# A change to a kernel

A Trainium2 kernel in Tile for eight cores. Each change is traced through the code before it is run; then its result is given, and at the end why.

## The inputs

From the reference program:

~~~python
kernel_name = 'mk_prb_d1_jaxref_r8_197b30'
_drawn_inputs = setup_float32
def setup_float32(seed: int=0):
    np.random.seed(seed)
    _w = jnp.asarray
    def _L0_attn_setup():
        import jax, jax.numpy as jnp
        import numpy as np
        import math
        HIDDEN = 128
        HEADS = 16
        HEAD_DIM = HIDDEN // HEADS
        key = jax.random.key(0)
        ks = jax.random.split(key, 7)
        B, S = (2, 256)
        scale = 1.0 / math.sqrt(HIDDEN)
        return {'x': jax.random.normal(ks[0], (B, S, HIDDEN), dtype=jnp.float32), 'Wq': jax.random.normal(ks[1], (HIDDEN, HIDDEN), dtype=jnp.float32) * scale, 'Wk': jax.random.normal(ks[2], (HIDDEN, HIDDEN), dtype=jnp.float32) * scale, 'Wv': jax.random.normal(ks[3], (HIDDEN, HIDDEN), dtype=jnp.float32) * scale, 'Wo': jax.random.normal(ks[4], (HIDDEN, HIDDEN), dtype=jnp.float32) * scale, 'quantum_phase': jax.random.normal(ks[5], (HEADS, HEAD_DIM), dtype=jnp.float32), 'quantum_amplitude': jnp.ones((HEADS, HEAD_DIM), dtype=jnp.float32)}
    _L0_attn_in = _L0_attn_setup()
    def _L0_ffn_setup():
        import jax, jax.numpy as jnp
        import numpy as np
        TOP_K = 2
        key = jax.random.key(0)
        k1, k2, k3, k4 = jax.random.split(key, 4)
        B, S, H, F, E = (2, 256, 128, 352, 8)
        hidden_states = jax.random.normal(k1, (B, S, H), dtype=jnp.float32)
        wqkv = jax.random.normal(k2, (3 * E, H), dtype=jnp.float32) * 0.02
        w1 = jax.random.normal(k3, (E, 2 * F, H), dtype=jnp.float32) * 0.02
        w2 = jax.random.normal(k4, (E, H, F), dtype=jnp.float32) * 0.02
        return {'hidden_states': hidden_states, 'wqkv': wqkv, 'w1': w1, 'w2': w2}
    _L0_ffn_in = _L0_ffn_setup()
    _d = {'L0_attn_x': _L0_attn_in['x'], 'L0_attn_Wq': _L0_attn_in['Wq'], 'L0_attn_Wk': _L0_attn_in['Wk'], 'L0_attn_Wv': _L0_attn_in['Wv'], 'L0_attn_Wo': _L0_attn_in['Wo'], 'L0_attn_quantum_phase': _L0_attn_in['quantum_phase'], 'L0_attn_quantum_amplitude': _L0_attn_in['quantum_amplitude'], 'L0_ffn_wqkv': _L0_ffn_in['wqkv'], 'L0_ffn_w1': _L0_ffn_in['w1'], 'L0_ffn_w2': _L0_ffn_in['w2']}
    _x0 = _d['L0_attn_x']
    _d['L0_attn_x'] = jax.random.normal(jax.random.fold_in(jax.random.key(0), 1), (1, 2048, 128), dtype=_x0.dtype)
    del _x0
    return _d
def setup_float32(seed=0):
    import zlib
    import numpy as np
    out = dict(_drawn_inputs(seed))
    spreads = {'L0_attn_quantum_amplitude': (1.0, 0.6)}
    factors = {'L0_attn_Wq': 3.564,
     'L0_attn_Wk': 3.18,
     'L0_attn_quantum_phase': 3.175,
     'L0_ffn_wqkv': 8.0,
     'L0_ffn_w1': 8.0,
     'L0_ffn_w2': 8.0}
    for name, (base, spread) in spreads.items():
        noise = np.random.default_rng([zlib.crc32(name.encode()), seed]).standard_normal(out[name].shape)
        drawn = base * np.exp(spread * noise) if base else spread * noise
        out[name] = jnp.asarray(drawn.astype(out[name].dtype))
    for name, factor in factors.items():
        out[name] = (out[name] * factor).astype(out[name].dtype)
    return out
def setup_inputs():
    return {k: jnp.asarray(v).astype(jnp.bfloat16) for k, v in setup_float32(0).items()}
~~~

## The kernel

This version passes the check below.

~~~python
import contextlib
import math
import numpy as np
import ml_dtypes
import concourse.bass as bass
import concourse.tile as tile
from concourse import mybir
F32 = mybir.dt.float32
F16 = mybir.dt.float16
BF = mybir.dt.bfloat16
I32 = mybir.dt.int32
OP = mybir.AluOpType
AF = mybir.ActivationFunctionType
AX = mybir.AxisListType
CORES = ("core_a", "core_b", "hbm")
ALL = [list(range(8))]
S = 2048
T = 16
OFF = 72.0
MS = 64.0
def input_shard_spec():
    return {
        "L0_attn_Wq": (None, CORES),
        "L0_attn_Wk": (None, CORES),
        "L0_attn_Wv": (None, CORES),
        "L0_attn_quantum_phase": (CORES, None),
        "L0_attn_quantum_amplitude": (CORES, None),
        "L0_ffn_w1": (CORES, None, None),
        "L0_ffn_w2": (CORES, None, None),
    }
NB, NP = 8, 8
def bc(ap, axis, n):
    a = ap.unsqueeze(axis)
    shape = list(a.shape)
    shape[axis] = n
    return a.to_broadcast(shape)
def kernel(tc: tile.TileContext, ins: dict, outs: list) -> None:
    nc = tc.nc
    x = ins["L0_attn_x"]
    out = outs[0]
    w1, w2, wqkv = ins["L0_ffn_w1"], ins["L0_ffn_w2"], ins["L0_ffn_wqkv"]
    Wo = ins["L0_attn_Wo"]
    tok = (np.arange(128)[:, None] * T + np.arange(T)[None, :]).astype(np.float64)
    ang = 2 * np.pi * tok / S
    sel_np = np.zeros((128, 36))
    for g in range(4):
        for d in range(9):
            sel_np[32 * g + d, 9 * (g % 2) + d] = 2.0 ** -14 if d < 8 else 1.0
            sel_np[32 * g + d, 18 + 9 * (g % 2) + d] = 1.0
    tri_np = np.broadcast_to(np.tril(np.ones((8, 8)), -1).reshape(1, 64), (128, 64))
    c32_np = np.concatenate([np.cos(ang), np.sin(ang), np.eye(128), tri_np], 1).astype(np.float32)
    sh = np.zeros((128, 128))
    sh[(np.arange(128) + 1) % 128, np.arange(128)] = 1.0
    c16_np = np.concatenate([
        np.eye(128).astype(ml_dtypes.bfloat16).view(np.uint16),
        (np.eye(128) - 1.0 / 128).astype(ml_dtypes.bfloat16).view(np.uint16),
        np.eye(128).astype(np.float16).view(np.uint16),
        sh.astype(np.float16).view(np.uint16),
        sel_np.astype(ml_dtypes.bfloat16).view(np.uint16)], 1).view(ml_dtypes.bfloat16)
    d32 = nc.inline_tensor(c32_np, name="c_f32")
    d16 = nc.inline_tensor(c16_np, name="c_b16")
    ET = mybir.EngineType
    with contextlib.ExitStack() as es:
        P = es.enter_context(tc.sbuf_pool(name="main", bufs=1))
        WK = es.enter_context(tc.sbuf_pool(name="work", bufs=2))
        PS = es.enter_context(tc.psum_pool(name="psS", bufs=2))
        PA = es.enter_context(tc.psum_pool(name="psA", bufs=1))
        PM = es.enter_context(tc.psum_pool(name="psM", bufs=1))
        PF = es.enter_context(tc.psum_pool(name="psF", bufs=2))
        es.enter_context(tc.manual_schedule(engines={ET.PE, ET.Activation, ET.DVE, ET.SP, ET.Pool}))
        def misc(shape, dt):
            return PM.tile(shape, dt, name="m", tag="m")
        def fbank(shape, dt):
            return PF.tile(shape, dt, name="f", tag="f")
        def warm(n, dst=None):
            if dst is None:
                dst = fbank([128, 512], F32)[:]
            while n > 0:
                w = min(n, 512)
                nc.tensor.matmul(dst[:, 0:w], lhsT=c16[:, 0:128], rhs=(xs[:, 0:4, :].rearrange("p t c -> p (t c)"))[:, 0:w], start=True, stop=True)
                n -= w
        acc = PA.tile([128, 2, 256], F32, name="acc")
        acc2 = acc[:].rearrange("p b c -> p (b c)")
        xs = P.tile([128, T, 128], BF, name="xs")
        xv = x.rearrange("o (p t) h -> (o p) t h", t=T)
        ph = P.tile([128, 16], BF, name="ph")
        am = P.tile([128, 16], BF, name="am")
        c16 = P.tile([128, 548], BF, name="c16")
        c32 = P.tile([128, 224], F32, name="c32")
        wn = P.tile([128, 3, 16], BF, name="wn")
        nc.scalar.dma_start(out=c16[:, 0:256], in_=d16[:, 0:256])
        nc.gpsimd.dma_start(out=ph[:], in_=ins["L0_attn_quantum_phase"].rearrange("h d -> (h d)").partition_broadcast(128))
        nc.scalar.dma_start(out=am[:], in_=ins["L0_attn_quantum_amplitude"].rearrange("h d -> (h d)").partition_broadcast(128))
        nc.scalar.preload_act_table(AF.Sin)
        for q in range(4):
            nc.sync.dma_start(out=xs[:, 4 * q:4 * q + 4, :], in_=xv[:, 4 * q:4 * q + 4, :])
        for i, n in enumerate(("q", "k", "v")):
            nc.gpsimd.dma_start(out=wn[:, i, :], in_=ins["L0_attn_W" + n][:, :])
        nc.sync.dma_start(out=c16[:, 256:548], in_=d16[:, 256:548])
        nc.sync.dma_start(out=c32[:], in_=d32[:])
        w1n = P.tile([88, 8, 128], BF, name="w1n")
        w2n = P.tile([128, 512], BF, name="w2n")
        nc.gpsimd.memset(w2n[:].bitcast(mybir.dt.uint32), 0)
        nc.sync.dma_start(out=w1n[:], in_=w1[0, :, :].rearrange("(c p) h -> p c h", p=88))
        wr = P.tile([24, 128], BF, name="wr")
        wo = P.tile([128, 128], BF, name="wo")
        pid = nc.sync.partition_id()
        nc.sync.dma_start(out=w2n[:, bass.ds((pid * 96) % 128, 352)], in_=w2[0, :, :])
        xo = P.tile([128, 2, 128], BF, name="xo")
        nc.sync.dma_start(out=xo[:], in_=xv[:, bass.ds(pid * 2, 2), :])
        idb, cmat, idh, shm = c16[:, 0:128], c16[:, 128:256], c16[:, 256:384].bitcast(F16), c16[:, 384:512].bitcast(F16)
        cs = c32[:, 0:32].rearrange("p (a t) -> p a t", a=2)
        sel, sel1 = c16[:, 512:530], c16[:, 530:548]
        idf, tri = c32[:, 32:160], c32[:, 160:224].rearrange("p (a b) -> p a b", a=8)
        KN = P.tile([128, T, 2, 32], F16, name="KN")
        QN = P.tile([128, T, 2, 2, 32], F16, name="QN")
        V = P.tile([128, T, 2, 32], F16, name="V")
        KS = P.tile([128, 2, 2, 32], F16, name="KS")
        WS = P.tile([128, 1216], BF, name="WS")
        U32 = mybir.dt.uint32
        flat = lambda t: t[:].rearrange("p t h d -> p (t h d)").bitcast(U32)
        nc.vector.memset(flat(KN), 0)
        nc.vector.memset(KN[:, :, :, 0:1], MS)
        nc.vector.memset(QN[:].rearrange("p t r h d -> p (t r h d)").bitcast(U32), 0)
        nc.vector.memset(KS[:].rearrange("p h g d -> p (h g d)").bitcast(U32), 0)
        avg = P.tile([128, 1], BF, name="avg")
        nc.gpsimd.memset(avg[:], 1.0 / 128)
        eps = P.tile([128, 1], F32, name="eps")
        nc.gpsimd.memset(eps[:], 1e-5)
        tix = P.tile([128, T, 2], I32, name="tix")
        nc.gpsimd.iota(tix[:], pattern=[[1, T], [0, 2]], base=0, channel_multiplier=0)
        nc.gpsimd.memset(flat(V), 0)
        nc.gpsimd.memset(V[:, :, :, 8:9], 2.0 ** -14)
        KB = P.tile([128, 2, T // 2, 128], F16, name="KB")
        nc.gpsimd.memset(KB[:].rearrange("p g j c -> p (g j c)").bitcast(U32), 0)
        KST = P.tile([128, 2, 128], F16, name="KST")
        nc.gpsimd.memset(KST[:].rearrange("p h c -> p (h c)").bitcast(U32), 0)
        nc.gpsimd.dma_start(out=wr[:], in_=wqkv[:, :])
        nc.gpsimd.dma_start(out=wo[:], in_=Wo[:, :])
        mo = P.tile([128, 4, 16], F32, name="mo")
        RND = 1.5 * 2.0 ** 23
        nc.vector.tensor_scalar(mo[:, 0, :], ph[:], 1.0 / (2 * math.pi), 0.25, OP.mult, OP.add)
        nc.vector.tensor_scalar(mo[:, 1, :], mo[:, 0, :], RND, -RND, OP.add, OP.add)
        nc.vector.tensor_tensor(mo[:, 2, :], mo[:, 0, :], mo[:, 1, :], OP.subtract)
        nc.scalar.activation(mo[:, 3, :], mo[:, 2, :], AF.Sin, scale=6.283185)
        nc.scalar.preload_act_table(AF.Sqrt)
        xT = P.tile([128, T, 128], BF, name="xT")
        xc2 = P.tile([128, T, 128], BF, name="xc2")
        kz = KN[:].rearrange("p t h d -> p (t h d)")
        for _ in range(4):
            nc.tensor.matmul(acc2, lhsT=kz[:, 0:128], rhs=kz[:, 0:512], start=True, stop=True)
        def xq(q):
            pt = (misc if q == 2 else fbank)([128, 4, 128], BF)
            for t in range(4):
                nc.tensor.transpose(pt[:, t, :], xs[:, 4 * q + t, :], idb)
            nc.vector.tensor_copy(xT[:, 4 * q:4 * q + 4, :], pt[:])
        def center(q):
            c = acc2 if q == 2 else PS.tile([128, 512], F32, name="cq", tag="s")[:]
            nc.tensor.matmul(c, lhsT=cmat, rhs=xT[:, 4 * q:4 * q + 4, :].rearrange("p t c -> p (t c)"), start=True, stop=True)
            nc.scalar.activation(xc2[:, 4 * q:4 * q + 4, :].rearrange("p t c -> p (t c)"), c, AF.Square)
        mod2 = P.tile([128, 2, 16], F32, name="mod2")
        wc = P.tile([128, 48], F16, name="wc")
        pj = []
        def proj(u):
            pj.append(fbank([128, 8, 64], F32))
            for t in range(8):
                nc.tensor.matmul(pj[u][:, t, 0:48], lhsT=xT[:, 8 * u + t, :], rhs=wc[:], start=True, stop=True)
        xq(0)
        xq(1)
        xq(2)
        for i, c in enumerate((8.0 ** -0.25, 2.0 ** -0.5)):
            nc.vector.scalar_tensor_tensor(mod2[:, i, :], mo[:, 3, :], c, am[:], OP.mult, OP.mult)
        center(0)
        center(1)
        psw = misc([128, 3, 16], F32)
        nc.tensor.matmul(psw[:].rearrange("p a b -> p (a b)"), lhsT=cmat, rhs=wn[:].rearrange("p a b -> p (a b)"), start=True, stop=True)
        nc.vector.tensor_tensor(wc[:, 0:32].rearrange("p (a b) -> p a b", a=2), psw[:, 0:2, :], bc(mod2[:, 0, :], 1, 2), OP.mult)
        nc.vector.tensor_tensor(wc[:, 32:48], psw[:, 2, :], mod2[:, 1, :], OP.mult)
        xq(3)
        center(2)
        proj(0)
        center(3)
        proj(1)
        pvar = misc([128, T], F32)
        for t in range(T):
            nc.tensor.matmul(pvar[:, t:t + 1], lhsT=xc2[:, t, :], rhs=avg[:], start=True, stop=True)
        wt = PS.tile([128, 2, 1024], BF, name="wt", tag="s")
        for c in range(8):
            nc.tensor.transpose(wt[:, 0, 88 * c:88 * c + 88], w1n[:, c, :], idb[0:88, 0:88])
        warm(2560, acc2)
        for c in range(4):
            nc.tensor.transpose(wt[:, 1, 128 * c:128 * c + 128], w2n[:, 128 * c:128 * c + 128], idb)
        n2 = P.tile([128, T, 2], F32, name="n2")
        nm = P.tile([128, 2], F32, name="nm")
        oh = P.tile([128, T, 2], F32, name="oh")
        sd = P.tile([128, T], F32, name="sd")
        rs = P.tile([128, T], F32, name="rs")
        ab = P.tile([128, 2, T], F32, name="ab")
        kv = P.tile([128, T, 32], F32, name="kv")
        ks = P.tile([128, T, 2, 8], F32, name="ks")
        kr = P.tile([128, 2, 8], F32, name="kr")
        oa = P.tile([128, 2, 2, T], F32, name="oa")
        ar = P.tile([128, 2, 2], F32, name="ar")
        for u in range(2):
            nc.vector.tensor_reduce(n2[:, 8 * u:8 * u + 8], pj[u][:, :, 16:32].rearrange("p t (h d) -> p t h d", h=2), AX.X, OP.max, apply_absolute_value=True)
        nc.vector.scalar_tensor_tensor(n2[:].bitcast(I32), n2[:].bitcast(I32), -16, tix[:], OP.bitwise_and, OP.bitwise_or)
        nc.vector.tensor_reduce(nm[:], n2[:].rearrange("p t h -> p h t"), AX.X, OP.max)
        for u in range(2):
            nc.scalar.copy(kv[:, 8 * u:8 * u + 8, :], pj[u][:, :, 16:48])
            if u == 0:
                nc.scalar.activation(sd[:], pvar[:], AF.Sqrt, bias=eps[:])
        nc.scalar.preload_act_table(AF.Exp)
        nc.vector.tensor_tensor(oh[:], n2[:], bc(nm[:], 1, T), OP.is_equal)
        for u in range(2):
            if u:
                nc.vector.reciprocal(rs[:], sd[:])
            nc.vector.tensor_tensor(ks[:, 8 * u:8 * u + 8], pj[u][:, :, 16:32].rearrange("p t (h d) -> p t h d", h=2), bc(oh[:, 8 * u:8 * u + 8], 3, 8), OP.mult)
        nc.vector.tensor_tensor(ab[:], cs, bc(rs[:], 1, 2), OP.mult)
        def rot(dst, c0, t0, t1, cs=(0, 1)):
            for u in range(2):
                lo, hi = max(t0, 8 * u), min(t1, 8 * u + 8)
                for a in cs:
                    if lo < hi:
                        nc.vector.tensor_tensor(dst[:, lo:hi, :, 1 + 8 * a:9 + 8 * a],
                                                pj[u][:, lo - 8 * u:hi - 8 * u, c0:c0 + 16].rearrange("p t (h d) -> p t h d", h=2),
                                                bc(bc(ab[:, a, lo:hi], 2, 2), 3, 8), OP.mult)
        nc.vector.tensor_reduce(kr[:], ks[:].rearrange("p t h d -> p h d t"), AX.X, OP.add)
        nc.gpsimd.tensor_tensor(oa[:], bc(ab[:], 1, 2), bc(oh[:].rearrange("p t h -> p h t"), 2, 2), OP.mult)
        rot(QN[:, :, 0], 0, 0, 4, (0,))
        nc.vector.tensor_reduce(ar[:], oa[:], AX.X, OP.add)
        rot(QN[:, :, 0], 0, 0, 4, (1,))
        KSd = KS[:].rearrange("p h g d -> p (h g d)")
        for h in range(2):
            nc.vector.tensor_tensor(KSd[:, 96 * h + 1:96 * h + 17].rearrange("p (a d) -> p a d", a=2), bc(kr[:, h], 1, 2), bc(ar[:, h], 2, 8), OP.mult)
        for a in range(2):
            nc.gpsimd.tensor_tensor(KN[:, :, :, 1 + 8 * a:9 + 8 * a], kv[:, :, 0:16].rearrange("p t (h d) -> p t h d", h=2), bc(bc(ab[:, a], 2, 2), 3, 8), OP.mult)
        vr = P.tile([128, T + 1, 16], F16, name="vr")
        nc.gpsimd.tensor_tensor(vr[:, 0:T, :], kv[:, :, 16:32], bc(rs[:], 2, 16), OP.mult)
        def qrep(t0, n):
            nc.vector.tensor_copy(QN[:, t0:t0 + n, 1], QN[:, t0:t0 + n, 0])
        def qxpose(dst, t0, n, eng):
            pt = misc([128, n, 128], F16)
            for t in range(n):
                src = QN[:, t0 + t] if isinstance(t0, int) else QN[:, bass.ds(t0 + t, 1)].rearrange("p o r h d -> p (o r) h d")
                nc.tensor.transpose(pt[:, t, :], src.rearrange("p r h d -> p (r h d)"), idh)
            eng(dst, pt[:])
        QT1, q2s = {}, {}
        def qt1(k):
            QT1[k] = WK.tile([128, 4, 128], F16, name="qt1", tag="qt1")
            qxpose(QT1[k][:], 4 * k, 4, nc.vector.tensor_copy)
        QT1[0] = WK.tile([128, 4, 128], F16, name="qt1", tag="qt1")
        nc.scalar.copy(WS[:, 0:704], wt[:, 0, 0:704])
        qxpose(QT1[0][:, 0:2], 0, 2, nc.scalar.copy)
        nc.scalar.copy(WS[:, 704:1216], wt[:, 1, 0:512])
        WA, WG = (P.tile([128, 8, 352], BF, name=n) for n in ("WA", "WG"))
        W2 = P.tile([128, 8, 512], BF, name="W2")
        def share(dst, src, pat="R p f -> S p R f"):
            with tc.collective(replica_groups=ALL, shared_outs=[dst], sems=1) as cc:
                (recv,) = cc.sems
                inc = cc.remote_dma_broadcast_einops(dst, src, remote_sem=recv, repeat=pat)
                cc.wait_inc(recv, inc, acquire=[dst])
        kst = acc2[0:64, 0:128].bitcast(F16)
        for h in range(2):
            nc.tensor.transpose(kst[:, 128 * h:128 * h + 128], KS[:, h].rearrange("p g d -> p (g d)"), idh)
        nc.vector.tensor_copy(KST[0:64].rearrange("p h c -> p (h c)"), kst)
        qrep(0, 4)
        KT = P.tile([128, 8, 128], F16, name="KT")
        def ktmake():
            pt = PS.tile([128, 2, 8, 128], F16, name="ktp", tag="s")
            for j in range(8):
                if j == 4:
                    submax_mm(0)
                nc.tensor.transpose(pt[:, j // 4, j % 4, :], KN[:, 2 * j:2 * j + 2, :, :].rearrange("p t h d -> p (t h d)"), idh)
            for j in range(2):
                nc.scalar.copy(KT[:, 4 * j:4 * j + 4, :], pt[:, j, 0:4, :])
        sub = {}
        def submax_mm(b):
            ps = misc([128, 2, 2, 128], F32)
            for t in range(2):
                nc.tensor.matmul(ps[:, t].rearrange("p h c -> p (h c)"), lhsT=QT1[b // 2][:, 2 * (b % 2) + t, :], rhs=KST[:].rearrange("p h c -> p (h c)"), start=True, stop=True)
            sub[b] = ps
        def submax(b):
            if b not in sub:
                submax_mm(b)
            ps = sub[b]
            sm = WK.tile([128, 2, 2], F32, name="sm", tag="sm")
            nc.vector.tensor_reduce(sm[:], ps[:], AX.X, OP.max)
            nc.vector.tensor_scalar(QN[:, 2 * b:2 * b + 2, :, :, 0], bc(sm[:], 2, 2), OFF, -1.0 / MS, OP.add, OP.mult)
        def q2make(b, n=2):
            q2 = WK.tile([128, 2 * n, 128], F16, name="qt2", tag=f"qt2{n}")
            qxpose(q2[:], 2 * b, 2 * n, nc.vector.tensor_copy)
            for j in range(n):
                q2s[b + j] = q2[:, 2 * j:2 * j + 2, :]
        ktmake()
        submax(0)
        warm(1536, acc2)
        q2make(0, 1)
        warm(768, acc2)
        with tc.collective(replica_groups=ALL, shared_outs=[WA[:], WG[:], W2[:]], sems=3) as cc:
            parts = [(WA, 0, 352), (WG, 352, 704), (W2, 704, 1216)]
            incs = [cc.remote_dma_broadcast_einops(w[:], WS[:, lo:hi], remote_sem=sem, repeat="R p f -> S p R f")
                    for sem, (w, lo, hi) in zip(cc.sems, parts)]
            for sem, inc, (w, _, _) in zip(cc.sems, incs, parts):
                cc.wait_inc(sem, inc, acquire=[w[:]])
        def kbmake(eng, j):
            for g in range(2):
                eng.tensor_copy(KB[32 * g:32 * g + 32, g, j:j + 4, :], KT[32 * g:32 * g + 32, j:j + 4, :])
        def vmake():
            psv = misc([128, 16], F32)
            nc.tensor.matmul(psv[:], lhsT=shm, rhs=vr[:, 0, :], start=True, stop=True)
            nc.vector.tensor_copy(vr[:, T, :], psv[:])
            for h in range(2):
                nc.gpsimd.tensor_tensor(V[:, :, h, 0:8], vr[:, 0:T, 8 * h:8 * h + 8], vr[:, 1:T + 1, 8 * h:8 * h + 8], OP.add)
            kbmake(nc.gpsimd, 0)
        wrT = P.tile([128, 24], F32, name="wrT")
        def wrmake():
            pt = misc([128, 24], BF)
            nc.tensor.transpose(pt[:], wr[:], idb[0:24, 0:24])
            nc.vector.tensor_copy(wrT[:], pt[:])
        xno = P.tile([128, 2, 128], F32, name="xno")
        xT32 = P.tile([128, 2, 128], F32, name="xT32")
        xTb = P.tile([128, 256], BF, name="xTb")
        mx = P.tile([128, 2, 24], F32, name="mx")
        pe = P.tile([128, 2, 8, 8], F32, name="pe")
        pm = P.tile([128, 2, 8], F32, name="pm")
        den = P.tile([128, 2, 8], F32, name="den")
        lg = P.tile([128, 2, 8], F32, name="lg")
        rk = P.tile([128, 2, 8, 8], F32, name="rk")
        rq = P.tile([128, 2, 8, 8], F32, name="rq")
        mk = P.tile([128, 2, 8], F32, name="mk")
        top = P.tile([128, 2], F32, name="top")
        cden = P.tile([128, 2], F32, name="cden")
        cw = P.tile([128, 2, 8], F32, name="cw")
        so = P.tile([128, 2, 6], F32, name="so")
        ma = P.tile([128, 2, 2], F32, name="ma")
        ro = P.tile([128, 2], F32, name="ro")
        mhalf = P.tile([128, 2], F32, name="mhalf")
        nc.gpsimd.memset(mhalf[:], -0.5)
        def own_st():
            for t in range(2):
                nc.vector.bn_stats(so[:, t, :], xo[:, t, :])
            for t in range(2):
                nc.vector.bn_aggr(ma[:, t, :], so[:, t, :])
            nc.gpsimd.tensor_scalar(ro[:], ma[:, :, 1], 1e-5, None, OP.add)
            nc.gpsimd.tensor_tensor(ro[:], ro[:], mhalf[:], OP.pow)
        def own_xn():
            for t in range(2):
                nc.vector.tensor_scalar(xno[:, t, :], xo[:, t, :], ma[:, t, 0:1], ro[:, t:t + 1], OP.subtract, OP.mult)
        def own_xT():
            pt = misc([128, 2, 128], F32)
            for t in range(2):
                nc.tensor.transpose(pt[:, t, :], xno[:, t, :], idf)
            nc.vector.tensor_copy(xT32[:], pt[:])
            nc.vector.tensor_copy(xTb[:], xT32[:].rearrange("p t c -> p (t c)"))
        def router1():
            pr = misc([128, 2, 24], F32)
            for t in range(2):
                nc.tensor.matmul(pr[:, t, :], lhsT=xT32[:, t, :], rhs=wrT[:], start=True, stop=True)
            nc.vector.tensor_copy(mx[:], pr[:])
            nc.gpsimd.tensor_tensor(pe[:], bc(mx[:, :, 0:8], 3, 8), bc(mx[:, :, 8:16], 2, 8), OP.mult)
        def router2():
            nc.vector.tensor_reduce(pm[:], pe[:], AX.X, OP.max)
            nc.gpsimd.tensor_tensor(pe[:], pe[:], bc(pm[:], 3, 8), OP.subtract)
        def router3():
            nc.scalar.activation(pe[:], pe[:], AF.Exp)
        def router4():
            nc.vector.tensor_reduce(den[:], pe[:], AX.X, OP.add)
            nc.vector.reciprocal(den[:], den[:])
            nc.gpsimd.tensor_tensor(pe[:], pe[:], bc(den[:], 3, 8), OP.mult)
            nc.gpsimd.tensor_tensor(pe[:], pe[:], bc(mx[:, :, 16:24], 2, 8), OP.mult)
        def router5():
            nc.vector.tensor_reduce(lg[:], pe[:], AX.X, OP.add)
            nc.vector.tensor_reduce(top[:], lg[:], AX.X, OP.max)
            nc.vector.tensor_tensor(rk[:], bc(lg[:], 2, 8), bc(lg[:], 3, 8), OP.is_equal)
            nc.gpsimd.tensor_tensor(rk[:], rk[:], bc(tri, 1, 2), OP.mult)
            nc.vector.tensor_tensor(rq[:], bc(lg[:], 2, 8), bc(lg[:], 3, 8), OP.is_gt)
            nc.gpsimd.tensor_tensor(rk[:], rk[:], rq[:], OP.add)
            nc.gpsimd.tensor_tensor(lg[:], lg[:], bc(top[:], 2, 8), OP.subtract)
        def router5b():
            nc.vector.tensor_reduce(mk[:], rk[:], AX.X, OP.add)
        def router6():
            nc.scalar.activation(lg[:], lg[:], AF.Exp)
        def router7():
            nc.vector.scalar_tensor_tensor(lg[:], mk[:], 2.0, lg[:], OP.is_lt, OP.mult)
            nc.vector.tensor_reduce(cden[:], lg[:], AX.X, OP.add)
            nc.vector.reciprocal(cden[:], cden[:])
            nc.vector.scalar_tensor_tensor(cw[:], lg[:], 0.5, bc(cden[:], 2, 8), OP.mult, OP.mult)
        evy = P.tile([128, 8, 2, 128], BF, name="evy")
        ysend = P.tile([128, 2, 128], BF, name="ysend")
        yacc = P.tile([128, 2, 128], F32, name="yacc")
        F = {}
        he = P.tile([128, 22, 256], BF, name="he")
        def h1(w, n):
            pa = fbank([128, 2, 256], F32)
            for c in range(2):
                k = 128 * (2 * n + c)
                nc.tensor.matmul(pa[:, c, :], lhsT=w[:].rearrange("p e f -> p (e f)")[:, k:k + 128], rhs=xTb[:], start=True, stop=True)
            return pa
        def f_a(n):
            F[n] = [h1(WA, n)]
        def f_tanh(n):
            th = WK.tile([128, 2, 256], F32, name="th", tag="th")
            nc.scalar.activation(th[:], F[n][0][:], AF.Tanh, scale=0.5)
            F[n].append(th)
        def f_u(n):
            pa, th = F[n]
            u = WK.tile([128, 2, 256], F32, name="u", tag="u")
            nc.vector.scalar_tensor_tensor(u[:], th[:], 1.0, pa[:], OP.add, OP.mult)
            F[n] = [u]
        def f_g(n):
            F[n].append(h1(WG, n))
        def f_he(n):
            u, pg = F[n]
            nc.vector.tensor_tensor(he[:, 2 * n:2 * n + 2, :], u[:], pg[:], OP.mult)
        Y = {}
        def f_y(e):
            py = misc([128, 2, 128], F32)
            k0, k1 = 352 * e // 128, (352 * e + 351) // 128
            for t in range(2):
                for k in range(k0, k1 + 1):
                    nc.tensor.matmul(py[:, t, :], lhsT=he[:, k, 128 * t:128 * t + 128], rhs=W2[:, e, 128 * (k - k0):128 * (k - k0) + 128], start=(k == k0), stop=(k == k1))
            Y[e] = py
        def f_dve3(e):
            py = Y[e]
            for t in range(2):
                dst = ysend if e == 7 else yacc
                src = xo if e == 0 else yacc
                nc.vector.scalar_tensor_tensor(dst[:, t, :], py[:, t, :], cw[:, t, e:e + 1], src[:, t, :], OP.mult, OP.add)
        def ffn_share():
            share(evy[:].rearrange("p r t c -> p r (t c)"), ysend[:].rearrange("p t c -> p (t c)"))
        NS = NB * NP
        P0 = 3
        pts, o = {}, {}
        fc = P.tile([128, T], BF, name="fc")
        ones = P.tile([128, 1], BF, name="ones")
        nc.gpsimd.memset(ones[:], 1.0)
        evs = [P.tile([128, 512], F16, name=f"ev{k}") for k in range(4)]
        def scores(i):
            b, k, par = i // NP, i % NP // 2, i % 2
            sc = PS.tile([128, 2, 2, 256], F32, name="sc", tag="s")
            for jj in range(2):
                for h in range(2):
                    g = 2 * par + h
                    a, r = (KT[32 * g:32 * g + 32], q2s[b][32 * g:32 * g + 32]) if par or i < 4 else (KB[:, g], q2s[b])
                    nc.tensor.matmul(sc[:, h, jj, :], lhsT=a[:, 2 * k + jj, :], rhs=r.rearrange("p t c -> p (t c)"), start=True, stop=True)
            return sc
        def expo(i, sc):
            pt = WK.tile([128, 2, 2, 256], BF, name="pt", tag="pt", bufs=6)
            nc.scalar.activation(pt[:], sc[:], AF.Exp)
            pts[i] = pt
        def pv2(i, last=NP // 2 - 1):
            b, k = i // NP, i % NP // 2
            for jj in range(2):
                for par in range(2):
                    for h in range(2):
                        g = 2 * par + h
                        nc.tensor.matmul(acc[32 * g:32 * g + 32, b % 2, :], lhsT=V[:, 2 * (2 * k + jj) + par, h, :], rhs=pts[i + par][:, h, jj, :], start=(k + jj == 0), stop=(k == last and jj == 1))
        def nat7():
            nat = misc([128, 2, 2, 9], F32)
            for t in range(2):
                nc.tensor.matmul(nat[:, t].rearrange("p h d -> p (h d)"), lhsT=o[7][0][:, 128 * t:128 * t + 128], rhs=sel1, start=(t == 0), stop=False)
            o[7].append(nat)
        def pvn(i):
            nat = o[7][1]
            k, par = i % NP // 2, i % 2
            for jj in range(2):
                for h in range(2):
                    for t in range(2):
                        nc.tensor.matmul(nat[:, t, h, :], lhsT=pts[i][:, h, jj, 128 * t:128 * t + 128], rhs=V[:, 2 * (2 * k + jj) + par, h, 0:9],
                                         start=False, stop=(jj + par + h + t == 4))
        def fin7():
            nat = o[7].pop()
            rl = P.tile([128, 2, 2], F32, name="rl7")
            on = P.tile([128, 2, 2, 8], F16, name="on7")
            nc.vector.reciprocal(rl[:], nat[:, :, :, 8])
            nc.vector.scalar_tensor_tensor(on[:], nat[:, :, :, 0:8], 2.0 ** -14, bc(rl[:], 3, 8), OP.mult, OP.mult)
            o[7].append(on)
        def fin1(b, n):
            oT = WK.tile([128, 256 * n], BF, name="oT", tag=f"oT{n}")
            nc.vector.tensor_copy(oT[:], acc[:, b % 2:b % 2 + n, :].rearrange("p b c -> p (b c)"))
            o[b] = [oT]
        def fin2(b, n):
            oT = o[b][0]
            nat = misc([128, 2 * n, 2, 9], F32)
            for t in range(2 * n):
                nc.tensor.matmul(nat[:, t].rearrange("p h d -> p (h d)"), lhsT=oT[:, 128 * t:128 * t + 128], rhs=sel, start=True, stop=True)
            rl = WK.tile([128, 2 * n, 2], F32, name="rl", tag=f"rl{n}")
            on = WK.tile([128, 2 * n, 2, 8], F16, name="on", tag=f"on{n}")
            nc.vector.reciprocal(rl[:], nat[:, :, :, 8])
            nc.vector.tensor_tensor(on[:], nat[:, :, :, 0:8], bc(rl[:], 3, 8), OP.mult)
            o[b].append(on)
        def fin3(b, n, dst=None):
            on = o[b][1]
            po = misc([16, 2 * n, 128], F16)
            for t in range(2 * n):
                nc.tensor.transpose(po[:, t, :], on[:, t].rearrange("p h d -> p (h d)"), idh)
            if dst is not None:
                nc.vector.tensor_copy(dst, po[:].rearrange("p t c -> p (t c)"))
                return
            osend = WK.tile([16, 256 * n], F16, name="osend", tag=f"osend{n}")
            nc.vector.tensor_copy(osend[:], po[:].rearrange("p t c -> p (t c)"))
            share(evs[b // 2][:, 256 * (b % 2):256 * (b % 2 + n)], osend[:], "R p f -> S (R p) f")
        def fin4(b, n, check=True):
            ev = evs[b // 2][:, 256 * (b % 2):256 * (b % 2 + n)]
            pf = fbank([128, 2 * n, 128], F32)
            for t in range(2 * n):
                nc.tensor.matmul(pf[:, t, :], lhsT=ev[:, 128 * t:128 * t + 128], rhs=wo[:], start=True, stop=True)
            ot = WK.tile([128, 2 * n, 128], BF, name="ot", tag=f"ot{n}", bufs=4 if n == 2 else 2)
            nc.vector.tensor_tensor(ot[:], pf[:], evy[:, b:b + n].rearrange("p r t c -> p (r t) c"), OP.add)
            if check:
                nc.vector.tensor_scalar(fc[:, 2 * b:2 * b + 2 * n], pf[:, :, 0], 0.0, 0.0, OP.mult, OP.is_equal)
            nc.sync.dma_start(out=out.rearrange("o (p t) h -> (o p) t h", t=T)[:, 2 * b:2 * b + 2 * n, :], in_=ot[:])
        def exact():
            nc.vector.memset(QN[:, :, :, :, 0:1], 0.0)
            mp = P.tile([128, 2, 2, 2], F32, name="mp")
            oall = P.tile([16, S], F16, name="oall")
            with tc.For_i(0, NB, 1) as b:
                qe = WK.tile([128, 2, 128], F16, name="qe", tag="qe")
                qxpose(qe[:], 2 * b, 2, nc.vector.tensor_copy)
                for t in range(2):
                    for g in range(4):
                        se = PS.tile([128, 2, 512], F32, name="se", tag="s")
                        for c in range(2):
                            nc.tensor.matmul(se[:, c, :], lhsT=qe[32 * g:32 * g + 32, t, :], rhs=KT[32 * g:32 * g + 32, 4 * c:4 * c + 4, :].rearrange("p j c -> p (j c)"), start=True, stop=True)
                        nc.vector.tensor_reduce(mp[:, t, g % 2, g // 2:g // 2 + 1], se[:].rearrange("p a c -> p (a c)"), AX.X, OP.max)
                sm = WK.tile([128, 2, 2], F32, name="sm", tag="sm")
                nc.vector.tensor_reduce(sm[:], mp[:], AX.X, OP.max)
                nc.vector.tensor_scalar(QN[:, bass.ds(2 * b, 2), :, :, 0], bc(sm[:], 2, 2), -1.0 / MS, None, OP.mult)
                q2 = WK.tile([128, 2, 128], F16, name="qx", tag="qx")
                qxpose(q2[:], 2 * b, 2, nc.vector.tensor_copy)
                q2s[0] = q2[:]
                for i in range(NP):
                    expo(i, scores(i))
                    if i % 2:
                        pv2(i - 1)
                fin1(0, 1)
                fin2(0, 1)
                fin3(0, 1, oall[:, bass.ds(256 * b, 256)])
            for k in range(4):
                share(evs[k][:], oall[:, 512 * k:512 * k + 512], "R p f -> S (R p) f")
            for k in range(4):
                fin4(2 * k, 2, False)
        A = {i: [] for i in range(NS)}
        M = {p: [] for p in range(NS // 2)}
        D = {p: [] for p in range(NS // 2)}
        E = {p: [] for p in range(NS // 2)}
        def at(d, i, f, *a):
            d[i].append((f, a))
        FIN = [(0, 2), (2, 2), (4, 2), (6, 1), (7, 1)]
        for b, n in FIN[:4]:
            at(M, 4 * (b + n), fin1, b, n)
        at(M, 0, qxpose, QT1[0][:, 2:4], 2, 2, nc.vector.tensor_copy)
        at(A, 0, vmake)
        at(M, 0, kbmake, nc.vector, 4)
        at(M, 0, rot, QN[:, :, 0], 0, 4, 16)
        at(M, 0, qrep, 4, 12)
        at(E, 0, submax, 1)
        at(D, 0, own_st)
        at(M, 3, wrmake)
        at(D, 1, own_xn)
        at(M, 2, q2make, 1, 1)
        at(E, 2, own_xT)
        at(E, 3, router1)
        at(D, 4, router2)
        at(A, 10, router3)
        at(D, 5, router4)
        at(D, 6, router5)
        at(D, 7, router5b)
        at(A, 16, router6)
        at(D, 8, router7)
        at(M, 4, qt1, 1)
        at(E, 4, submax, 2)
        at(E, 5, submax, 3)
        at(E, 6, q2make, 2)
        for k in range(2, 4):
            at(E, 9, qt1, k) if k == 2 else at(M, 8 * k - 8, qt1, k)
            at(M, 8 * k - 4, submax, 2 * k)
            at(M, 8 * k - 3, submax, 2 * k + 1)
            at(M, 8 * k - 2, q2make, 2 * k)
        for b, n in FIN[:3]:
            at(M, 4 * (b + n) + (2 if b == 0 else 1), fin2, b, n)
            at(M if b else E, 4 * (b + n) + (2 if b else 3), fin3, b, n)
        for n in range(11):
            p = P0 + 2 * n
            at(E, p, f_a, n)
            at(A, 2 * p + 2, f_tanh, n)
            at(D, p + 1, f_u, n)
            at(E, p + 1, f_g, n)
            at(D, p + 2, f_he, n)
        for e in range(8):
            p = P0 + 2 * ((352 * e + 351) // 256) + 3
            at(E, p, f_y, e)
            at(E, p, f_dve3, e)
        at(D, P0 + 24, ffn_share)
        at(E, 28, fin2, 6, 1)
        at(E, 29, fin4, 0, 2)
        at(E, 29, fin3, 6, 1)
        at(E, 30, fin4, 2, 2)
        def run(d, i):
            for f, a in d[i]:
                f(*a)
        for i in range(NS):
            sc = scores(i)
            if i % 2 == 0 and i:
                p = i // 2 - 1
                if p < 2 or p >= P0 + 24:
                    warm(256, None if p else acc2)
                run(E, p)
            expo(i, sc)
            run(A, i)
            if i % 2:
                p = i // 2
                if i >= 3:
                    pv2(i - 3, NP // 2 - (2 if i == NS - 1 else 1))
                if i == NS - 1:
                    warm(512)
                    fin1(7, 1)
                    nat7()
                    pvn(i - 1)
                elif p < 2:
                    warm(256 if p else 768, None if p else acc2)
                run(M, p)
                run(D, p)
        pvn(NS - 1)
        warm(256)
        fin7()
        fin3(7, 1)
        for b, n in FIN[2:]:
            fin4(b, n)
        fi = P.tile([1, 1], I32, name="fi")
        pc = misc([1, T], F32)
        nc.tensor.matmul(pc[:], lhsT=ones[:], rhs=fc[:], start=True, stop=True)
        with nc.allow_low_precision("a count"):
            nc.vector.tensor_reduce(fi[:], pc[:], AX.X, OP.add)
        good = nc.values_load(fi[0:1, 0:1], min_val=0, max_val=S)
        with tc.If(good < S, preferred_fallthrough_block=False):
            exact()
~~~

## The check

Each version is built for the chip and then run in the instruction-level simulator with its race detector on. The run must end, and the outputs must be finite and agree with the reference within bounds. A version can fail by a data race, a semaphore race, a deadlock, NaN or inf, wrong values, a read of memory that it has not written, or a refusal by the build. The simulator fills memory that was never written with NaN and refuses most reads of bytes that still belong to an earlier tile. Tile gives a tile its slot at its first write; tiles of one tag take their slots in the order in which the code first writes them, while other ready work may be reordered; a deadlock over slots is found when the kernel is built. The race detector takes semaphore waits and drains, with what follows from them, as order. Queue order serves between TensorE's matmuls and transposes, except in the row-tile case below; on another engine it does not order a compute instruction's write after an earlier compute instruction's read, whatever the distance. It also counts as data races, when nothing orders them, two engines on one PSUM bank and 32-partition quadrant, reads included; two matmuls from different row tiles of one tiling mode into one bank and quadrant; and two Pool instructions in which different Q7 cores both read or both write the same 16 partitions, the cores being counted from each operand's start partition. A wait on an engine's compute instruction covers its earlier compute instructions. Most reads of SBUF or PSUM bytes last written under another tensor's name are refused, padding included.

## Change 1, to the kernel above

~~~diff
--- before.py
+++ after.py
@@ -113,7 +113,7 @@
         sel, sel1 = c16[:, 512:530], c16[:, 530:548]
         idf, tri = c32[:, 32:160], c32[:, 160:224].rearrange("p (a b) -> p a b", a=8)
         KN = P.tile([128, T, 2, 32], F16, name="KN")
-        QN = P.tile([128, T, 2, 2, 32], F16, name="QN")
+        QN = P.tile([128, T, 2, 32], F16, name="QN")
         V = P.tile([128, T, 2, 32], F16, name="V")
         KS = P.tile([128, 2, 2, 32], F16, name="KS")
         WS = P.tile([128, 1216], BF, name="WS")
@@ -121,12 +121,14 @@
         flat = lambda t: t[:].rearrange("p t h d -> p (t h d)").bitcast(U32)
         nc.vector.memset(flat(KN), 0)
         nc.vector.memset(KN[:, :, :, 0:1], MS)
-        nc.vector.memset(QN[:].rearrange("p t r h d -> p (t r h d)").bitcast(U32), 0)
+        nc.vector.memset(flat(QN), 0)
         nc.vector.memset(KS[:].rearrange("p h g d -> p (h g d)").bitcast(U32), 0)
         avg = P.tile([128, 1], BF, name="avg")
         nc.gpsimd.memset(avg[:], 1.0 / 128)
         eps = P.tile([128, 1], F32, name="eps")
         nc.gpsimd.memset(eps[:], 1e-5)
+        moff = P.tile([128, 1], F32, name="moff")
+        nc.gpsimd.memset(moff[:], -OFF)
         tix = P.tile([128, T, 2], I32, name="tix")
         nc.gpsimd.iota(tix[:], pattern=[[1, T], [0, 2]], base=0, channel_multiplier=0)
         nc.gpsimd.memset(flat(V), 0)
@@ -226,9 +228,9 @@
                                                 bc(bc(ab[:, a, lo:hi], 2, 2), 3, 8), OP.mult)
         nc.vector.tensor_reduce(kr[:], ks[:].rearrange("p t h d -> p h d t"), AX.X, OP.add)
         nc.gpsimd.tensor_tensor(oa[:], bc(ab[:], 1, 2), bc(oh[:].rearrange("p t h -> p h t"), 2, 2), OP.mult)
-        rot(QN[:, :, 0], 0, 0, 4, (0,))
+        rot(QN[:], 0, 0, 4, (0,))
         nc.vector.tensor_reduce(ar[:], oa[:], AX.X, OP.add)
-        rot(QN[:, :, 0], 0, 0, 4, (1,))
+        rot(QN[:], 0, 0, 4, (1,))
         KSd = KS[:].rearrange("p h g d -> p (h g d)")
         for h in range(2):
             nc.vector.tensor_tensor(KSd[:, 96 * h + 1:96 * h + 17].rearrange("p (a d) -> p a d", a=2), bc(kr[:, h], 1, 2), bc(ar[:, h], 2, 8), OP.mult)
@@ -236,13 +238,11 @@
             nc.gpsimd.tensor_tensor(KN[:, :, :, 1 + 8 * a:9 + 8 * a], kv[:, :, 0:16].rearrange("p t (h d) -> p t h d", h=2), bc(bc(ab[:, a], 2, 2), 3, 8), OP.mult)
         vr = P.tile([128, T + 1, 16], F16, name="vr")
         nc.gpsimd.tensor_tensor(vr[:, 0:T, :], kv[:, :, 16:32], bc(rs[:], 2, 16), OP.mult)
-        def qrep(t0, n):
-            nc.vector.tensor_copy(QN[:, t0:t0 + n, 1], QN[:, t0:t0 + n, 0])
         def qxpose(dst, t0, n, eng):
             pt = misc([128, n, 128], F16)
             for t in range(n):
-                src = QN[:, t0 + t] if isinstance(t0, int) else QN[:, bass.ds(t0 + t, 1)].rearrange("p o r h d -> p (o r) h d")
-                nc.tensor.transpose(pt[:, t, :], src.rearrange("p r h d -> p (r h d)"), idh)
+                src = QN[:, t0 + t] if isinstance(t0, int) else QN[:, bass.ds(t0 + t, 1)].rearrange("p o h d -> p (o h) d")
+                nc.tensor.transpose(pt[:, t, :], bc(src.rearrange("p h d -> p (h d)"), 1, 2), idh)
             eng(dst, pt[:])
         QT1, q2s = {}, {}
         def qt1(k):
@@ -262,13 +262,12 @@
         kst = acc2[0:64, 0:128].bitcast(F16)
         for h in range(2):
             nc.tensor.transpose(kst[:, 128 * h:128 * h + 128], KS[:, h].rearrange("p g d -> p (g d)"), idh)
-        nc.vector.tensor_copy(KST[0:64].rearrange("p h c -> p (h c)"), kst)
-        qrep(0, 4)
+        nc.vector.tensor_scalar(KST[0:64].rearrange("p h c -> p (h c)"), kst, 1.0 / MS, None, OP.mult)
         KT = P.tile([128, 8, 128], F16, name="KT")
         def ktmake():
             pt = PS.tile([128, 2, 8, 128], F16, name="ktp", tag="s")
             for j in range(8):
-                if j == 4:
+                if j == 2:
                     submax_mm(0)
                 nc.tensor.transpose(pt[:, j // 4, j % 4, :], KN[:, 2 * j:2 * j + 2, :, :].rearrange("p t h d -> p (t h d)"), idh)
             for j in range(2):
@@ -283,9 +282,7 @@
             if b not in sub:
                 submax_mm(b)
             ps = sub[b]
-            sm = WK.tile([128, 2, 2], F32, name="sm", tag="sm")
-            nc.vector.tensor_reduce(sm[:], ps[:], AX.X, OP.max)
-            nc.vector.tensor_scalar(QN[:, 2 * b:2 * b + 2, :, :, 0], bc(sm[:], 2, 2), OFF, -1.0 / MS, OP.add, OP.mult)
+            nc.vector.tensor_reduce(QN[:, 2 * b:2 * b + 2, :, 0], ps[:], AX.X, OP.max, negate=True)
         def q2make(b, n=2):
             q2 = WK.tile([128, 2 * n, 128], F16, name="qt2", tag=f"qt2{n}")
             qxpose(q2[:], 2 * b, 2 * n, nc.vector.tensor_copy)
@@ -444,9 +441,9 @@
                     a, r = (KT[32 * g:32 * g + 32], q2s[b][32 * g:32 * g + 32]) if par or i < 4 else (KB[:, g], q2s[b])
                     nc.tensor.matmul(sc[:, h, jj, :], lhsT=a[:, 2 * k + jj, :], rhs=r.rearrange("p t c -> p (t c)"), start=True, stop=True)
             return sc
-        def expo(i, sc):
+        def expo(i, sc, bias=-OFF):
             pt = WK.tile([128, 2, 2, 256], BF, name="pt", tag="pt", bufs=6)
-            nc.scalar.activation(pt[:], sc[:], AF.Exp)
+            nc.scalar.activation(pt[:], sc[:], AF.Exp, bias=moff[:] if bias else 0.0)
             pts[i] = pt
         def pv2(i, last=NP // 2 - 1):
             b, k = i // NP, i % NP // 2
@@ -511,7 +508,7 @@
                 nc.vector.tensor_scalar(fc[:, 2 * b:2 * b + 2 * n], pf[:, :, 0], 0.0, 0.0, OP.mult, OP.is_equal)
             nc.sync.dma_start(out=out.rearrange("o (p t) h -> (o p) t h", t=T)[:, 2 * b:2 * b + 2 * n, :], in_=ot[:])
         def exact():
-            nc.vector.memset(QN[:, :, :, :, 0:1], 0.0)
+            nc.vector.memset(QN[:, :, :, 0:1], 0.0)
             mp = P.tile([128, 2, 2, 2], F32, name="mp")
             oall = P.tile([16, S], F16, name="oall")
             with tc.For_i(0, NB, 1) as b:
@@ -525,12 +522,12 @@
                         nc.vector.tensor_reduce(mp[:, t, g % 2, g // 2:g // 2 + 1], se[:].rearrange("p a c -> p (a c)"), AX.X, OP.max)
                 sm = WK.tile([128, 2, 2], F32, name="sm", tag="sm")
                 nc.vector.tensor_reduce(sm[:], mp[:], AX.X, OP.max)
-                nc.vector.tensor_scalar(QN[:, bass.ds(2 * b, 2), :, :, 0], bc(sm[:], 2, 2), -1.0 / MS, None, OP.mult)
+                nc.vector.tensor_scalar(QN[:, bass.ds(2 * b, 2), :, 0], sm[:], -1.0 / MS, None, OP.mult)
                 q2 = WK.tile([128, 2, 128], F16, name="qx", tag="qx")
                 qxpose(q2[:], 2 * b, 2, nc.vector.tensor_copy)
                 q2s[0] = q2[:]
                 for i in range(NP):
-                    expo(i, scores(i))
+                    expo(i, scores(i), 0.0)
                     if i % 2:
                         pv2(i - 1)
                 fin1(0, 1)
@@ -552,11 +549,10 @@
         at(M, 0, qxpose, QT1[0][:, 2:4], 2, 2, nc.vector.tensor_copy)
         at(A, 0, vmake)
         at(M, 0, kbmake, nc.vector, 4)
-        at(M, 0, rot, QN[:, :, 0], 0, 4, 16)
-        at(M, 0, qrep, 4, 12)
+        at(M, 0, rot, QN[:], 0, 4, 16)
         at(E, 0, submax, 1)
         at(D, 0, own_st)
-        at(M, 3, wrmake)
+        at(E, 1, wrmake)
         at(D, 1, own_xn)
         at(M, 2, q2make, 1, 1)
         at(E, 2, own_xT)
~~~

### Trace

1. Hunks in order.
 - `QN` loses its replica dim: `[128, T, 2, 32]` F16, 2048 B per partition instead of 4096. Its memset becomes `flat(QN)`.
 - New `moff` `[128, 1]` F32, set to -72 on Pool.
 - Both early `rot` calls take `QN[:]`.
 - `qrep` goes. `qxpose` transposes a source broadcast to `[128, 2, 64]` with step 0.
 - The KST copy becomes a scale by 1/64, and `qrep(0, 4)` goes.
 - In `ktmake`, `submax_mm(0)` moves from j == 4 to j == 2 (PM tag `m`).
 - `submax` becomes one reduce into F16 `QN` with `negate=True`. The `sm` tile there goes.
 - `expo` gains a bias, `moff[:]` or 0.0.
 - `exact` follows the new shape and passes bias 0.0.
 - The schedule loses `qrep(4, 12)`, and `wrmake` moves from M 3 to E 1.

2. Who writes `QN` before its first read? `flat(QN)` rearranges "p t h d", four dims matching the new tile, so 1024 F16 elements become 512 uint32 words of zero. `rot` indexes `dst[:, lo:hi, :, 1 + 8 * a:9 + 8 * a]`; with `dst = QN[:]` that is `[128, n, 2, 8]`, the shape of the `pj` slice. For t 0..4, a=0 fills columns 1..8 and a=1 fills 9..16. Column 0 and columns 17..31 keep the memset zero. Every element is written under the name `QN`.

3. Does the broadcast transpose give the old layout? Formerly a row was (r h d) = 2·2·32 = 128 elements, with replica 1 copied from 0. Now `src` is `[128, 2, 32]`, flattened to `[128, 64]`, and `bc(..., 1, 2)` gives `[128, 2, 64]`: element 64r + 32h + d reads h, d for both r. Output partition 32·(2r + h) + d is the same as before. Dim 0 still steps one partition row; the later dims are element steps 0 and 1, and the Trainium skill on SBUF operands says later dims are element steps along the partition, which is exactly what is meant here. The source has 128 elements per partition for `pt[:, t, :]` of `[128, 128]`. The register-offset branch, "p o h d -> p (o h) d" with o = 1, again gives `[128, 2, 32]`. Whether the builder's `transpose` accepts a source with two free dims is in no printed line; this stays a small doubt on H.

4. Does the first transpose now carry something new into `submax_mm`? `qxpose(QT1[0][:, 0:2], 0, 2, ...)` ran before `qrep`, so rows 64..127 were zero; now they hold a copy of q. The matmul contracts 128 rows against `KST`, whose rows 64..127 are zero from the Pool memset, since only `KST[0:64]` is written. Finite times zero adds nothing. Row 0 also meets zero: `KSd[96 * h + 1:...]` starts at column 1.

5. Are the score values the same? Old: column 0 = -(max + 72)/64, key column 0 = `MS` = 64, so score = q·k - max - 72. New: KST = ks/64, so `ps` = q·ks/64, and the reduce stores -max(ps). Times 64 this is -max, and `bias=moff[:]` supplies -72 inside the Exp. The exponent agrees. F16 rounding of column 0 is one offset shared by all keys of a query and head, so it cancels in the division by the row sum; its magnitude is smaller than before because 72 is no longer included. Scaling by 2^-6 keeps F16 mantissas except for subnormally small key parts, which contribute little. `negate=True` is taken as negating the result; if it negated the input of the max, the offset would be -min and values would drift. The name beside `apply_absolute_value` suggests an output sign; no printed line defines it.

6. Is the reduce legal? Input `ps` `[128, 2, 2, 128]` F32 in PSUM, one bank; output `QN[:, 2b:2b+2, :, 0]` is `[128, 2, 2]` F16 in SBUF at even byte offsets. The narrow-write rule of the PSUM page concerns PSUM outputs; this one is in SBUF. A max accumulates no rounding error, whereas the printed `allow_low_precision("a count")` guards an add. A low-precision refusal for a max is possible only if the builder looks at dtype alone, which is not shown.

7. KST scaling: `tensor_scalar(..., kst, 1.0 / MS, None, OP.mult)` has the form of `own_st`'s call. It reads F16 from PSUM, where reads may be any dtype, and writes `[64, 256]` F16 to SBUF. One input, one immediate: legal.

8. Can the earlier `submax_mm(0)` deadlock? PE order: two KS transposes into `kst`, KN transposes j = 0, 1, then two matmuls into a fresh `m` tile, then j = 2..7. The `m` slot was last held by the `QT1[0]` transpose tile, released by `nc.scalar.copy`, which ACT issues before `ktmake`'s copies. The matmuls need KST, written by DVE after `kst`; DVE's earlier work waits on nothing later than these PE instructions. `ktp` occupies PS while j = 2 waits, and nothing before needs that slot. The wait closes on every path.

9. Bank order in that stretch: `submax_mm` writes the PM bank, `ktp` the PS banks, `kst` the acc bank. DVE reads `kst` before the matmuls can start, since they read KST. `warm(1536, acc2)` comes later still. Different banks are involved, and Tile orders the same-tile pairs.

10. Column 0 is written by DVE while PE reads `QN`? For b = 0, `submax(0)` writes after the matmul that read QT1, itself made from the PE transpose, and `q2make(0, 1)` transposes tiles 0, 1 afterwards. For b = 1, M 0 at i = 1 transposes tiles 2, 3; E 0 at i = 2 writes their column 0; M 2 at i = 5 transposes again. Middle: k = 2, `qt1` E 9, submax 4 at M 12, 5 at M 13, `q2make` M 14. Last: k = 3, M 16, M 20, M 21, M 22, with block 6 starting at i = 48. Each order is transpose, offset, transpose. Removed `qrep` has no reader left.

11. Bias: `moff` is written by `nc.gpsimd.memset(moff[:], -OFF)` well before the first `expo`; Tile adds the wait for ACT. A `[128, 1]` pointer bias is a form the ScalarE page names. In `exact` the bias is 0.0, because there the subtracted maximum is exact. `QN[:, bass.ds(2 * b, 2), :, 0]` is `[128, 2, 2]`, matching `sm[:]`; the t, h order agrees with `mp[:, t, g % 2, ...]`.

12. `wrmake` at E 1 runs at i = 4. `m` users then follow in order: `vmake` (i = 0), `qxpose` (1), `submax(1)` (2), `wrmake` (4), `q2make` (5), `own_xT` (6), `router1` (8). `wrT` is written before `router1` reads it. `wr` arrives by a Pool DMA issued before the loop, waiting on no loop work. Each `m` tile has its reader on DVE issued immediately after, so no slot cycle forms.

13. Weighing: no race, cycle or unwritten read appears. Remaining doubts are build refusals (the 3-D broadcast transpose source, F16 max output) and the meaning of `negate`. The riskiest new access is the doubled read in `qxpose`, closed by `bc(src.rearrange("p h d -> p (h d)"), 1, 2)`, which yields the 128 columns the old replica held. The forecast is that the version will pass, with H as the leading alternative.

Verdict before the run: it passes the check (chance of passing: 83 in 100).

### Result

The version was refused by the build.

~~~text
AssertionError: matmul: the stationary operand (lhsT) lowers to [[1024, 128], [0, 2], [1, 64]], which must be a [K, M] pattern with exactly one free dimension (got 3 dims including the partition dim); slice or rearrange lhsT so its free dims merge (the compiler back end: "RHS AP can only have one free dimension")
~~~

## Trying a fix

The message rejects a stationary operand with pattern [[1024, 128], [0, 2], [1, 64]]. The 1024 is the new row of `QN`, 16·2·32 elements over 128 partitions; [0, 2] is the step added by `bc(..., 1, 2)`; [1, 64] is one tile's (h d). A transpose loads its source as `lhsT`, which may have one free dimension, and steps 0 and 1 cannot merge. The changed transpose line in `qxpose` sets this off; step 3 noted the doubt but let it stand. The repair must fill output partitions 0..63 and 64..127 with the same 64 columns without storing the replica again. Two transposes of the plain 64-column source, one per output half, do that. All calls, `exact` included, go through this line, so mending it there serves every one.

~~~diff
--- before.py
+++ after.py
@@ -243,5 +243,6 @@
             for t in range(n):
                 src = QN[:, t0 + t] if isinstance(t0, int) else QN[:, bass.ds(t0 + t, 1)].rearrange("p o h d -> p (o h) d")
-                nc.tensor.transpose(pt[:, t, :], bc(src.rearrange("p h d -> p (h d)"), 1, 2), idh)
+                for r in range(2):
+                    nc.tensor.transpose(pt[64 * r:64 * r + 64, t, :], src.rearrange("p h d -> p (h d)"), idh)
             eng(dst, pt[:])
         QT1, q2s = {}, {}
~~~

Each source is now [[1024, 128], [1, 64]], one free dimension, like the `KS` transposes into `kst`. The halves start at partitions 0 and 64, use all 128 rows, and write different quadrants, so neither a row-tile collision nor accumulation arises. `pt` is fully written and no space is added. The start at 64 is new for a transpose, though `pv2` already writes there by matmul. The unreached F16 reduce and `negate=True` remain the main risks. Chance of passing: 77 in 100.

The patched version was refused by the build.

~~~text
AssertionError: matmul with a register-addressed operand needs every operand at partition 0; out starts at partition 64
~~~

### A second try, on top of the first

The first fault is gone; the first patch fell short in the register-addressed branch of `qxpose`. The message says that a matmul with a register-addressed operand needs every operand at partition 0, while `out` starts at partition 64. Only `exact` passes such a `t0`, as `2 * b` from `tc.For_i`, so `QN[:, bass.ds(t0 + t, 1)]` is the addressed source. For r = 1 the patched line writes `pt[64:128, t, :]`, which gives the 64. Calls with an integer `t0` are static and come earlier. One repair is to keep the register off TensorE. One DVE copy of the n tiles into a static tile `qs` does so, for both transposes of each loop pass, and the replica stays out of `QN`.

~~~diff
--- before.py
+++ after.py
@@ -240,7 +240,10 @@
         nc.gpsimd.tensor_tensor(vr[:, 0:T, :], kv[:, :, 16:32], bc(rs[:], 2, 16), OP.mult)
         def qxpose(dst, t0, n, eng):
+            if not isinstance(t0, int):
+                qs = WK.tile([128, n, 2, 32], F16, name="qs", tag="qs")
+                nc.vector.tensor_copy(qs[:], QN[:, bass.ds(t0, n)])
             pt = misc([128, n, 128], F16)
             for t in range(n):
-                src = QN[:, t0 + t] if isinstance(t0, int) else QN[:, bass.ds(t0 + t, 1)].rearrange("p o h d -> p (o h) d")
+                src = QN[:, t0 + t] if isinstance(t0, int) else qs[:, t]
                 for r in range(2):
                     nc.tensor.transpose(pt[64 * r:64 * r + 64, t, :], src.rearrange("p h d -> p (h d)"), idh)
~~~

The sources in `exact` are now static, so partition 64 is allowed as on the integer path. The copy follows the `QN` writes on DVE, and Tile makes each transpose wait for it. `qs` holds 256 bytes per slot in two slots, against 2048 freed by `QN`. DVE already takes a `bass.ds` operand in this loop. What remains is the simulator's judgement of the values, hence of `negate=True`, and of races. Chance of passing: 84 in 100.

The patched version passed the check.

The run confirms both repairs for the check; the patched version was not run on a chip. The patch cures the fault. Try 1's "so mending it there serves every one" is false: the next build refused the register-addressed calls. `QN` keeps its smaller shape, at the price of two transposes per tile and, in `exact`, one DVE copy for each `qxpose` call, so two copies in each loop pass. Whether the run entered `exact` is not shown, so its values are not proven.

## Why change 1 failed

The Trainium skill on the tensor engine gives the transpose as `out = in.T @ identity` and a matmul as `lhsT.T @ rhs`, so the data is the stationary operand; the first message limits its free dimensions. The stored replica met that limit, since (r h d) merged. The second message adds that a register-addressed operand confines every operand to partition 0. The old whole-tile output `pt[:, t, :]` began there.

On a chip. The build refuses this version, so no program exists and nothing reaches a chip.

The trace in hindsight. Step 3 went wrong. It checked element counts and the skill's rule that later dims are element steps, called the step-0 pattern "exactly what is meant here", and left the builder's acceptance as "a small doubt". It never named the matmul role of that source, though the old line `src.rearrange("p r h d -> p (r h d)")` yielded one free dimension and the change removed that. This was the sign to pursue.

Step 13 then called the doubled read "closed" by the very line that fails; counting 128 columns does not make them one dimension.

The F16 output of the max and `negate` (steps 5 and 6) were not faults for the check: the patched version keeps `submax`'s reduce as changed, and it passed. The register-offset branch, which step 3 checked only for its shape, brought a second refusal once the output was split.

To carry over. When a stored replica becomes a step-0 broadcast feeding a transpose or matmul, work out which operand is stationary and write out its [step, count] list. Outside DoubleRow, if more than one free dimension remains after merging, this build refuses it. If the output is split over partitions instead, look for register-addressed operands: with one, this build wants every operand at partition 0.
